# A change to a kernel

A Trainium2 kernel in raw Bass. Each change is traced through the code before it is run; then its result is given, and at the end why.

## The inputs

From the reference program:

~~~python
kernel_name = 'mk_adj_preln_d2_adj_r2_8e2663'
~~~

The reference program's inputs, by name, type and shape:

~~~text
x: float32 [128, 128, 128]
adj: float32 [128, 128]
L0_gnn_W1: float32 [128, 128]
L0_gnn_b1: float32 [128]
L0_gnn_W2: float32 [128, 128]
L0_gnn_b2: float32 [128]
L1_gnn_Wg0: float32 [128, 128]
L1_gnn_bg0: float32 [128]
L1_gnn_Wg1: float32 [128, 128]
L1_gnn_bg1: float32 [128]
L1_gnn_Wih: float32 [4, 512, 128]
L1_gnn_Whh: float32 [4, 512, 128]
L1_gnn_bih: float32 [4, 512]
L1_gnn_bhh: float32 [4, 512]
~~~

## The kernel

This version passes the check below. Parts that the changes do not touch are left out, as marked.

~~~python
from contextlib import ExitStack
import concourse.bass as bass
from concourse import mybir
F32 = mybir.dt.float32
ALU = mybir.AluOpType
ACT = mybir.ActivationFunctionType
AX_X = mybir.AxisListType.X
N = 128
NB = 128
CB = 4
CW = CB * N
GROUP = 4
GROUPS = NB // (CB * GROUP)
SKIPS = 4
GATES = 4
EPS = 1e-5
LOAD_PARTS = 8
STEPS = N - 2
LN_PER_STEP = 2
PLAIN_STEPS = STEPS - NB // LN_PER_STEP
SHIFTS = 16
LOCAL_PASSES = 2
PASSES = 1 + LOCAL_PASSES
HALF = N // 2
REFINEMENTS = 3
CLOSE = 2e-6
DEFLATED = 3.4e-7
BIG = 1e18
TINY = 1e-30
GATE_BLOCK = (0, 2, 1, 3)
GATE_FUNC = (ACT.Sigmoid, ACT.Tanh, ACT.Sigmoid, ACT.Sigmoid)
I_, G_, F_, O_ = range(4)
LSTM_BATCHES = {1: 4, 2: 8, 3: 8, 4: 16}
def gates_of(step):
    return [I_, G_, F_, O_] if step > 0 else [I_, G_, O_]
def lstm_plan():
    plan, units, gates, prods = {}, 0, 0, 0
    for p in range(1, SKIPS + 1):
        iters = NB // LSTM_BATCHES[p] // 2
        per_gates = 2 * sum(len(gates_of(s)) for s in range(p))
        per_prods = 2 * (p - 1)
        plan[p] = dict(iters=iters, units0=units, gates0=gates, prods0=prods,
                       units=2 * p, gates=per_gates, prods=per_prods)
        units += iters * 2 * p
        gates += iters * per_gates
        prods += iters * per_prods
    return plan, units
PLAN, UNITS = lstm_plan()
def unit_offsets(stream, step):
    gates = sum(2 * len(gates_of(s)) for s in range(step)) + stream * len(gates_of(step))
    prods = 2 * (step - 1) + stream if step > 0 else 0
    return 2 * step + stream, gates, prods
def build_program(nc, x, adj, W1, b1, W2, b2, Wg0, bg0, Wg1, bg1, Wih, Whh, bih, bhh, out):
    with ExitStack() as ctx:
        def sb(name, shape):
            return ctx.enter_context(nc.sbuf_tensor(name, shape, F32))
        def sem(name):
            return ctx.enter_context(nc.semaphore(name))
        X = sb("X", [N, NB * N])
        H = sb("H", [N, NB * N])
        gate_weights = sb("gate_weights", [N, 2 * SKIPS * GATES * N])
        ident = sb("ident", [N, N + 2])
        ones = sb("ones", [N, N])
        below = sb("below", [N, N])
        adj_s = sb("adj_s", [N, N])
        adj_T = sb("adj_T", [N, N])
        U = sb("U", [N, N])
        U_T = sb("U_T", [N, N])
# ... lines 69 to 72 left out
        bias_cols = sb("bias_cols", [N, 20])
# ... lines 74 to 80 left out
        sign_tmp = sb("sign_tmp", [N, 64])
# ... lines 82 to 88 left out
        def tile(width=N):
            taken[0] += width
            assert taken[0] <= 12 * CW
            return work[:, taken[0] - width:taken[0]]
# ... lines 93 to 99 left out
        Y, Y_T, LU, E = tile(), tile(), tile(), tile()
        pivots_v = pivots.rearrange("p (k s) -> p k s", s=SHIFTS)
        def slot(i):
            return work[:, i * CW:(i + 1) * CW]
        ln_slot = [slot(j) for j in range(GROUP)]
        slot_a = [slot(GROUP + j) for j in range(GROUP)]
        slot_b = [slot(2 * GROUP + j) for j in range(GROUP)]
        gate_slot = [[slot(6 * a + g) for g in range(4)] for a in range(2)]
        c_slot = [slot(6 * a + 4) for a in range(2)]
        h_slot = [slot(6 * a + 5) for a in range(2)]
        Xv = X[:, :].rearrange("p (b d) -> p b d", d=N)
        Hv = H[:, :].rearrange("p (b d) -> p b d", d=N)
        staged_weights = H[:, 0:2 * SKIPS * GATES * N].rearrange("p (m c) -> p m c", c=N)
        N_BLOCKS = 2 * SKIPS * GATES
        bank = [ctx.enter_context(nc.psum_tensor(f"bank{i}", [N, 512], F32)) for i in range(8)]
        p_x, p_row, p_prod, p_q = (bank[i][:, 0:N] for i in range(4))
        p_norm2, p_alpha = bank[2][:, N:N + 1], bank[4][:, 0:1]
        small_loaded, weights_loaded, x_loaded = sem("small_loaded"), sem("weights_loaded"), sem("x_loaded")
        stored, consts = sem("stored"), sem("consts")
        degree_psum, degree_ready, degree_root = sem("degree_psum"), sem("degree_ready"), sem("degree_root")
# ... lines 120 to 122 left out
        blocks_turned, blocks_copied = sem("blocks_turned"), sem("blocks_copied")
# ... lines 124 to 140 left out
        hidden_psum, hidden_ready, mlp_psum, mlp_ready = sem("hidden_psum"), sem("hidden_ready"), sem("mlp_psum"), sem("mlp_ready")
        back_psum, x1_ready, ln2_ready = sem("back_psum"), sem("x1_ready"), sem("ln2_ready")
        stats_ready = sem("stats_ready")
        z_psum, z_ready, g0_psum, g0_biased, g0_ready = sem("z_psum"), sem("z_ready"), sem("g0_psum"), sem("g0_biased"), sem("g0_ready")
        g1_psum, g1_ready, mix_psum, state_ready = sem("g1_psum"), sem("g1_ready"), sem("mix_psum"), sem("state_ready")
        gate_psum, gate_ready, c_ready, tanh_ready = sem("gate_psum"), sem("gate_ready"), sem("c_ready"), sem("tanh_ready")
        h_ready, cell_prod = sem("h_ready"), sem("cell_prod")
        h_copied, h_turned, result_ready = sem("h_copied"), sem("h_turned"), sem("result_ready")
        GATES_AHEAD, H_AHEAD, STATES_AHEAD, X1_AHEAD = 8, 2, GROUP, GROUP
        def rows4(a):
            return a.rearrange("p (b d) -> p b d", d=N)
        def windows(p, b0, step):
            return Hv[:, bass.ds(b0, LSTM_BATCHES[p]), step:step + p * (N // p - 1) + 1:p]
        def unit(t, p):
            nb, nw = LSTM_BATCHES[p], N // p
            return t[:, 0:nb * nw].rearrange("p (b w) -> p b w", w=nw)
        block = ctx.enter_context(nc.Block())
        @block.sync
        def _(sp):
            sp.dma_start(adj_s[:, :], adj).then_inc(small_loaded, 16)
            for i, a in enumerate((b1, b2, bg0, bg1)):
                sp.dma_start(bias_rows[16 + i:17 + i, :], a.rearrange("(o c) -> o c", o=1)).then_inc(weights_loaded, 16)
            sp.dma_start(bias_rows[0:16, :], bih.rearrange("p (g r) -> (p g) r", r=N)).then_inc(weights_loaded, 16)
            sp.dma_start(bias_rows2[:, :], bhh.rearrange("p (g r) -> (p g) r", r=N)).then_inc(weights_loaded, 16)
            for t, a in ((w1, W1), (w2, W2), (wg0, Wg0), (wg1, Wg1)):
                sp.dma_start(t[:, :], a).then_inc(weights_loaded, 16)
            sp.dma_start(staged_weights[:, 0:16, :], Wih.rearrange("p (g r) c -> r (p g) c", r=N)).then_inc(weights_loaded, 16)
            sp.dma_start(staged_weights[:, 16:32, :], Whh.rearrange("p (g r) c -> r (p g) c", r=N)).then_inc(weights_loaded, 16)
            part = NB // LOAD_PARTS
            for q in range(LOAD_PARTS):
                sp.dma_start(Xv[:, q * part:(q + 1) * part, :],
                             x[q * part:(q + 1) * part].rearrange("b n d -> n b d")).then_inc(x_loaded, 16)
            with sp.Fori(0, NB // CB) as c:
                sp.wait_ge(result_ready, c + 1)
                sp.dma_start(out[bass.ds(c * CB, CB)].rearrange("b n d -> n b d"),
                             Xv[:, bass.ds(c * CB, CB), :]).then_inc(stored, 16)
            sp.wait_ge(stored, 16 * (NB // CB))
        WEIGHT_LOADS = 16 * 12
        @block.gpsimd
        def _(gp):
            pool = nc.gpsimd
            pool.memset(ones[:, :], 1.0).then_inc(consts, 1)
            pool.memset(tiny_col, 1e-30).then_inc(consts, 1)
            pool.memset(eps_col, EPS).then_inc(consts, 1)
            pool.memset(ident[:, :], 0.0).then_inc(consts, 1)
            pool.memset(below[:, :], 1.0).then_inc(consts, 1)
            pool.iota(shift_index[:, :], [[1, SHIFTS]], base=1, channel_multiplier=0,
                      allow_small_or_imprecise_dtypes=True).then_inc(consts, 1)
            pool.iota(col_index[:, :], [[1, N]], base=0, channel_multiplier=0,
                      allow_small_or_imprecise_dtypes=True).then_inc(consts, 1)
            pool.iota(row_index, [[0, 1]], base=0, channel_multiplier=1,
                      allow_small_or_imprecise_dtypes=True).then_inc(consts, 1)
            gp.wait_ge(consts, 8)
            pool.affine_select(out=ident[:, 0:N], in_=ident[:, 0:N], compare_op=ALU.not_equal, fill=1.0,
                               base=0, pattern=[[-1, N]], channel_multiplier=1).then_inc(consts, 1)
            pool.affine_select(out=below[:, :], in_=below[:, :], compare_op=ALU.is_gt, fill=0.0,
                               base=0, pattern=[[-1, N]], channel_multiplier=1).then_inc(consts, 1)
            gp.wait_ge(ln1_done, NB)
            gp.wait_ge(vectors_ready, 1)
            for j in range(GROUP):
                pool.tensor_copy(ln_slot[j], H[:, j * CW:(j + 1) * CW]).then_inc(ln_slot_ready, 1)
            with gp.Fori(1, GROUPS) as g:
                for j in range(GROUP):
                    gp.wait_ge(agg_psum, g * GROUP + (j + 1 - GROUP))
                    pool.tensor_copy(ln_slot[j], H[:, bass.ds(g * (GROUP * CW) + j * CW, CW)]).then_inc(ln_slot_ready, 1)
            gp.wait_ge(h_ready, UNITS + H_AHEAD)
            for j in range(2):
                pool.tensor_copy(ln_slot[j], H[:, j * CW:(j + 1) * CW]).then_inc(h_copied, 1)
            with gp.Fori(1, NB // CB // 2) as c:
                for j in range(2):
                    gp.wait_ge(h_turned, c * 2 + (j - 1))
                    pool.tensor_copy(ln_slot[j], H[:, bass.ds(c * (2 * CW) + j * CW, CW)]).then_inc(h_copied, 1)
        @block.scalar
        def _(act):
            A_ = nc.scalar
            act.wait_ge(degree_ready, 1)
            A_.activation(small[:, 4:5], small[:, 3:4], ACT.Sqrt).then_inc(degree_root, 1)
            act.wait_ge(consts, 10)
            A_.copy(e_next, ident[:, 1:2]).then_inc(e_next_ready, 1)
            with act.Fori(0, STEPS) as k:
                act.wait_ge(x_col_ready, k + 1)
                A_.activation(x_diag, ident[:, 0:N], ACT.Copy, scale=x_col).then_inc(x_diag_ready, 1)
                A_.copy(e_now, ident[:, bass.ds(k + 1, 1)]).then_inc(columns_ready, 1)
                A_.copy(below_now, below[:, bass.ds(k + 1, 1)]).then_inc(columns_ready, 1)
                act.wait_ge(prod_ready, k + 1)
                A_.activation(small[:, 10:11], p_norm2, ACT.Sqrt, bias=tiny_col).then_inc(norm_ready, 1)
                act.wait_ge(next_row_psum, k + 1)
                A_.copy(next_row, p_row).then_inc(next_row_ready, 1)
                A_.copy(e_next, ident[:, bass.ds(k + 2, 1)]).then_inc(e_next_ready, 1)
            def ln_std():
                A_.activation(ln_var[:, :], ln_var[:, :], ACT.Sqrt, bias=eps_col, scale=1.0 / N).then_inc(ln_std_ready, 1)
            act.wait_ge(ln_var_ready, 1)
            ln_std()
            for m in range(N_BLOCKS // 4):
                act.wait_ge(blocks_turned, 4 * (m + 1))
                A_.copy(gate_weights[:, m * 512:(m + 1) * 512], bank[4 + m % 4][:, :]).then_inc(blocks_copied, 1)
            act.wait_ge(ln_scales, 2)
            with act.Fori(0, NB) as b:
                A_.activation(H[:, bass.ds(b * N, N)], X[:, bass.ds(b * N, N)], ACT.Relu,
                              bias=ln_shift[:, bass.ds(b, 1)], scale=ln_scale[:, bass.ds(b, 1)]).then_inc(ln1_done, 1)
            act.wait_ge(y_norm2, 1)
            A_.activation(small[:, 31:32], small[:, 30:31], ACT.Sqrt).then_inc(y_norm, 1)
            A_.copy(sign_tmp[:, 63:64], small[:, 30:31]).then_inc(gate_ready, GATES_AHEAD)
            A_.copy(sign_tmp[:, 62:63], small[:, 30:31]).then_inc(state_ready, STATES_AHEAD)
            A_.copy(sign_tmp[:, 61:62], small[:, 30:31]).then_inc(x1_ready, X1_AHEAD)
            act.wait_ge(vectors_ready, 1)
            with act.Fori(0, GROUPS) as g:
                for j in range(GROUP):
                    act.wait_ge(agg_psum, g * GROUP + (j + 1))
                    A_.copy(slot_a[j], bank[j][:, :]).then_inc(agg_ready, 1)
                for j in range(GROUP):
                    act.wait_ge(hidden_psum, g * GROUP + (j + 1))
                    A_.activation(slot_b[j], bank[4 + j][:, :], ACT.Relu, bias=b1_col).then_inc(hidden_ready, 1)
            act.wait_ge(ln_var_ready, 2)
            ln_std()
            act.wait_ge(ln_scales, 4)
            def normalise(g, j):
                for b in range(CB):
                    at = g * (GROUP * CB) + (j * CB + b)
                    last = A_.activation(ln_slot[j][:, b * N:(b + 1) * N], X[:, bass.ds(at * N, N)], ACT.Relu,
                                         bias=ln_shift[:, bass.ds(at, 1)], scale=ln_scale[:, bass.ds(at, 1)])
                last.then_inc(ln2_ready, 1)
            def second_layer(g, more):
                for j in range(GROUP):
                    act.wait_ge(g0_biased, g * GROUP + (j + 1))
                    A_.activation(slot_b[j], slot_b[j], ACT.Relu).then_inc(g0_ready, 1)
                if more:
                    for j in range(GROUP):
                        act.wait_ge(z_psum, g * GROUP + (j + 1))
                        normalise(g + 1, j)
                for j in range(GROUP):
                    act.wait_ge(mix_psum, g * GROUP + (j + 1))
                    A_.activation(H[:, bass.ds(g * (GROUP * CW) + j * CW, CW)], bank[4 + j][:, :], ACT.Relu).then_inc(state_ready, 1)
            for j in range(GROUP):
                normalise(0, j)
# ... lines 276 to 278 left out
            for p in range(1, SKIPS + 1):
                L = PLAN[p]
                with act.Fori(0, L['iters']) as it:
                    def gates(a, s):
                        u, g, _ = unit_offsets(a, s)
                        act.wait_ge(h_ready, it * L['units'] + (L['units0'] + u - 1 + H_AHEAD))
                        for n, gi in enumerate(gates_of(s)):
                            act.wait_ge(gate_psum, it * L['gates'] + (L['gates0'] + g + n + 1))
                            c = (p - 1) * GATES + GATE_BLOCK[gi]
                            A_.activation(unit(gate_slot[a][gi], p), unit(bank[4 * a + gi], p), GATE_FUNC[gi],
                                          bias=bias_cols[:, c:c + 1]).then_inc(gate_ready, 1)
                    def tanh_c(a, s):
                        u, _, _ = unit_offsets(a, s)
                        act.wait_ge(c_ready, it * L['units'] + (L['units0'] + u + 1))
                        A_.activation(unit(gate_slot[a][G_], p), unit(c_slot[a], p), ACT.Tanh).then_inc(tanh_ready, 1)
                    if p == 1:
                        gates(0, 0)
# ... lines 296 to 304 left out
        def _(pe):
            T = nc.tensor
            def mm(dst, lhsT, rhs, **kw):
                return T.matmul(dst, lhsT, rhs, start=kw.get("start", True), stop=kw.get("stop", True))
            pe.wait_ge(small_loaded, 16)
            pe.wait_ge(consts, 10)
            mm(bank[0][:, 0:1], adj_s[:, :], ones[:, 0:1]).then_inc(degree_psum, 1)
            pe.wait_ge(inv_root_ready, 1)
            mm(p_row, small[:, 6:7].to_broadcast([N, N]), ident[:, 0:N]).then_inc(inv_root_row, 1)
            pe.wait_ge(half_lap_ready, 1)
            T.transpose(p_x, B, ident[:, 0:N]).then_inc(half_lap_T, 1)
            with pe.Fori(0, STEPS) as k:
                pe.wait_ge(e_next_ready, k + 1)
                pe.wait_ge(x_col_ready, k + 1)
                mm(p_alpha, x_col.to_broadcast([N, N]), e_next).then_inc(alpha_psum, 1)
                pe.wait_ge(a_ready, k + 1)
                mm(bank[2][:, 0:N + 1], x_col.to_broadcast([N, N]), AX).then_inc(prod_ready, 1)
                mm(p_row, e_next.to_broadcast([N, N]), A).then_inc(next_row_psum, 1)
                pe.wait_ge(x_diag_ready, k + 1)
                mm(p_x, ones[:, :], x_diag).then_inc(x_row_ready, 1)
                pe.wait_ge(v_ready, k + 1)
                pe.wait_ge(q_ready, k + 1)
                mm(p_q, small[:, 14:15].to_broadcast([N, N]), Q_T).then_inc(vq_ready, 1)
            pe.wait_ge(tri_ready, 2)
            mm(p_x, ones[:, :], x_diag).then_inc(tri_rows, 1)
            mm(p_row, ones[:, :], Z).then_inc(tri_rows, 1)
            pe.wait_ge(setup_dve, 1)
            T.transpose(bank[4][:, 0:20], bias_rows[:, :], ident[0:20, 0:20]).then_inc(setup_pe, 1)
            T.transpose(bank[5][:, 0:N], adj_s[:, :], ident[:, 0:N]).then_inc(setup_pe, 1)
            pe.wait_ge(setup_dve, 2)
            mm(bank[6][:, 0:N], b2_col.to_broadcast([N, N]), ident[:, 0:N]).then_inc(setup_pe, 1)
            mm(bank[7][:, 0:N], bg1_col.to_broadcast([N, N]), ident[:, 0:N]).then_inc(setup_pe, 1)
            pe.wait_ge(setup_dve, 3)
            mm(bank[4][:, 0:N], ones[:, :], adj_T[:, :]).then_inc(setup_pe, 1)
            pe.wait_ge(setup_dve, 6)
            for m in range(N_BLOCKS):
                if m >= 16:
                    pe.wait_ge(blocks_copied, m // 4 - 3)
                T.transpose(bank[4 + m // 4 % 4][:, (m % 4) * N:(m % 4 + 1) * N], staged_weights[:, m, :],
                            ident[:, 0:N]).then_inc(blocks_turned, 1)
            pe.wait_ge(index_sum_ready, 1)
            mm(bank[2][:, 0:1], B, ones[:, 0:1]).then_inc(index_ready, 1)
            pe.wait_ge(y_ready, 1)
            T.transpose(p_x, Y_T, ident[:, 0:N]).then_inc(y_turned, 1)
            pe.wait_ge(y_copied, 1)
            mm(p_row, Q_T, Y).then_inc(qy_psum, 1)
            mm(p_prod, Y, Q_T).then_inc(qy_psum, 1)
            with pe.Fori(0, REFINEMENTS) as r:
                pe.wait_ge(u_ready, r + 1)
                pe.wait_ge(ut_ready, r + 1)
                mm(p_row, lap, U[:, :]).then_inc(lu_psum, 1)
                mm(p_x, U[:, :], U[:, :]).then_inc(gram_psum, 1)
                pe.wait_ge(lu_ready, r + 1)
                mm(p_prod, U[:, :], LU).then_inc(rayleigh_psum, 1)
                pe.wait_ge(lam_ready, r + 1)
                mm(p_q, small[:, 3:4].to_broadcast([N, N]), ident[:, 0:N]).then_inc(lam_row, 1)
                pe.wait_ge(e_ready, r + 1)
                mm(p_x, U_T[:, :], E).then_inc(correction_psum, 1)
                mm(p_row, E, U_T[:, :]).then_inc(correction_psum, 1)
            pe.wait_ge(signed_ready, 1)
            T.transpose(p_x, U_T[:, :], ident[:, 0:N]).then_inc(signed_turned, 1)
            def per_batch(dst, src, rhs):
                for b in range(CB):
                    last = mm(dst[:, b * N:(b + 1) * N], src[:, b * N:(b + 1) * N], rhs)
                return last
            pe.wait_ge(vectors_ready, 1)
            with pe.Fori(0, GROUPS) as g:
                def nth(j):
                    return g * GROUP + (j + 1)
# ... lines 374 to 376 left out
                for j in range(GROUP):
                    pe.wait_ge(agg_ready, nth(j))
                    pe.wait_ge(x1_ready, g * GROUP + (j + 1 - GROUP + X1_AHEAD))
                    mm(bank[4 + j][:, :], w1[:, :], slot_a[j]).then_inc(hidden_psum, 1)
                for j in range(GROUP):
                    pe.wait_ge(hidden_ready, nth(j))
                    per_batch(bank[j], slot_b[j], w2[:, :]).then_inc(mlp_psum, 1)
                for j in range(GROUP):
                    pe.wait_ge(mlp_ready, nth(j))
                    mm(bank[4 + j][:, :], U_T[:, :], slot_a[j]).then_inc(back_psum, 1)
            with pe.Fori(0, GROUPS) as g:
                def nth(j):
                    return g * GROUP + (j + 1)
                for j in range(GROUP):
                    pe.wait_ge(ln2_ready, nth(j))
                    per_batch(bank[j], ln_slot[j], adj_T[:, :]).then_inc(z_psum, 1)
                for j in range(GROUP):
                    pe.wait_ge(z_ready, nth(j))
                    pe.wait_ge(state_ready, g * GROUP + (j + 1 - GROUP + STATES_AHEAD))
                    mm(bank[4 + j][:, :], wg0[:, :], slot_a[j]).then_inc(g0_psum, 1)
                for j in range(GROUP):
                    pe.wait_ge(g0_ready, nth(j))
                    per_batch(bank[j], slot_b[j], wg1[:, :]).then_inc(g1_psum, 1)
                for j in range(GROUP):
                    pe.wait_ge(g1_ready, nth(j))
                    per_batch(bank[4 + j], slot_a[j], adj_T[:, :]).then_inc(mix_psum, 1)
            pe.wait_ge(state_ready, GROUPS * GROUP + STATES_AHEAD)
            for p in range(1, SKIPS + 1):
                L, nb = PLAN[p], LSTM_BATCHES[p]
                pe.wait_ge(h_ready, L['units0'] + H_AHEAD)
                with pe.Fori(0, L['iters']) as it:
                    for s in range(p):
                        for a in range(2):
                            u, g, _ = unit_offsets(a, s)
                            if s > 0:
                                pe.wait_ge(h_ready, it * L['units'] + (L['units0'] + u - 1 + H_AHEAD))
                            else:
                                behind = len(gates_of(p - 1)) if a == 0 else 0
                                pe.wait_ge(gate_ready, it * L['gates'] + (L['gates0'] + GATES_AHEAD - behind))
                            for gi in gates_of(s):
                                m = (p - 1) * GATES + GATE_BLOCK[gi]
                                w_in = gate_weights[:, m * N:(m + 1) * N]
                                w_state = gate_weights[:, (m + 16) * N:(m + 17) * N]
                                dst = unit(bank[4 * a + gi], p)
                                last = mm(dst, w_in, windows(p, it * (2 * nb) + a * nb, s), stop=(s == 0))
                                if s > 0:
                                    last = mm(dst, w_state, unit(h_slot[a], p), start=False)
                                last.then_inc(gate_psum, 1)
            def turn_back(j, copied, read):
                pe.wait_ge(h_copied, copied)
                if read is not None:
                    pe.wait_ge(result_ready, read)
                for b in range(CB):
                    last = mm(bank[j][:, b * N:(b + 1) * N], ln_slot[j][:, b * N:(b + 1) * N], ident[:, 0:N])
                last.then_inc(h_turned, 1)
            pe.wait_ge(h_ready, UNITS + H_AHEAD)
            for j in range(2):
                turn_back(j, j + 1, None)
            with pe.Fori(1, NB // CB // 2) as c:
                for j in range(2):
                    turn_back(j, c * 2 + (j + 1), c * 2 + (j - 1))
        @block.vector
        def _(dve):
            V = nc.vector
            done = [0]
            def then(ins):
                done[0] += 1
                ins.then_inc(dve_step, 1)
                dve.wait_ge(dve_step, done[0])
            def c(i):
                return small[:, i:i + 1]
            def stt(dst, in0, scalar, in1, op0, op1):
                return V.scalar_tensor_tensor(dst, in0, scalar, in1, op0, op1)
            def diagonal(dst, src):
                return V.tensor_tensor_reduce(scratch, src, ident[:, 0:N], 1.0, 0.0, ALU.mult, ALU.add, dst)
            dve.wait_ge(small_loaded, 16)
            dve.wait_ge(consts, 10)
            dve.wait_ge(degree_psum, 1)
            then(V.tensor_reduce(c(0), adj_s[:, :], AX_X, ALU.add))
# ... lines 456 to 459 left out
            then(stt(c(2), c(1), -1.0, c(0), ALU.mult, ALU.add))
            V.tensor_scalar(c(3), c(2), 1.0, None, ALU.add).then_inc(degree_ready, 1)
            dve.wait_ge(degree_root, 1)
            then(V.reciprocal(c(5), c(4)))
# ... lines 464 to 485 left out
                def ops(ins):
                    step[0] += 1
                    ins.then_inc(dve_step, 1)
                def after(n):
                    dve.wait_ge(dve_step, k * OPS + (before + n))
# ... lines 491 to 534 left out
            dve.wait_ge(a_ready, STEPS + 1)
            V.tensor_tensor(x_diag, ident[:, 0:N], A, ALU.mult).then_inc(tri_ready, 1)
            V.tensor_tensor(Z, ident[:, 1:N + 1], A, ALU.mult).then_inc(tri_ready, 1)
            def ln_variance():
                def half(i):
                    return ln_stats[:, i:6 * (NB - 1) + i + 1:6]
                then(V.tensor_tensor(ln_var[:, :], half(1), half(4), ALU.subtract))
                then(stt(ln_var[:, :], ln_var[:, :], N / 4.0, ln_var[:, :], ALU.mult, ALU.mult))
                then(V.tensor_tensor(ln_var[:, :], ln_var[:, :], half(2), ALU.add))
                then(V.tensor_tensor(ln_mean2[:, :], half(1), half(4), ALU.add))
                V.tensor_tensor(ln_var[:, :], ln_var[:, :], half(5), ALU.add).then_inc(ln_var_ready, 1)
            def ln_factors(n):
                dve.wait_ge(ln_std_ready, n)
                V.reciprocal(ln_scale[:, :], ln_var[:, :]).then_inc(ln_scales, 1)
                dve.wait_ge(ln_scales, 2 * n - 1)
                stt(ln_shift[:, :], ln_mean2[:, :], -0.5, ln_scale[:, :], ALU.mult, ALU.mult).then_inc(ln_scales, 1)
            ln_variance()
            dve.wait_ge(tri_rows, 2)
            then(V.tensor_copy(d_row, p_x))
            then(V.tensor_copy(e_row, p_row))
            ln_factors(1)
            dve.wait_ge(weights_loaded, WEIGHT_LOADS)
            V.tensor_tensor(bias_rows[0:16, :], bias_rows[0:16, :], bias_rows2[:, :], ALU.add).then_inc(setup_dve, 1)
            dve.wait_ge(setup_pe, 1)
            V.tensor_copy(bias_cols[:, :], bank[4][:, 0:20]).then_inc(setup_dve, 1)
            dve.wait_ge(setup_pe, 2)
            V.tensor_copy(adj_T[:, :], bank[5][:, 0:N]).then_inc(setup_dve, 1)
            dve.wait_ge(setup_pe, 4)
# ... lines 563 to 565 left out
            dve.wait_ge(setup_dve, 2)
            V.tensor_scalar(bg0_term[:, :], bank[4][:, 0:N], bg0_col, None, ALU.mult).then_inc(setup_dve, 1)
            then(stt(scratch, e_row, -1.0, e_row, ALU.mult, ALU.mult))
            then(V.tensor_scalar(neg_e2, scratch, 1e-30, None, ALU.subtract))
# ... lines 570 to 577 left out
            def nonzero_pivot(pivot):
                return V.tensor_scalar(pivot, pivot, TINY, None, ALU.add)
# ... lines 580 to 625 left out
                def then_pass(ins):
                    step[0] += 1
                    ins.then_inc(dve_step, 1)
                    dve.wait_ge(dve_step, ps * PASS_OPS + (pass0 - PASS_OPS + step[0]))
# ... lines 630 to 686 left out
            def s(a, b):
                return sign_tmp[:, a:b]
# ... lines 689 to 705 left out
            def choose(dst, tmp_, flag, yes, no):
                then(V.tensor_tensor(tmp_, yes, no, ALU.subtract))
                then(V.tensor_tensor(dst, tmp_, flag, ALU.mult))
                then(V.tensor_tensor(dst, dst, no, ALU.add))
# ... lines 710 to 721 left out
                def then_refine(ins):
                    step[0] += 1
                    ins.then_inc(dve_step, 1)
                    dve.wait_ge(dve_step, r * REFINE_OPS + (refine0 + step[0]))
# ... lines 726 to 758 left out
            def per_row(t):
                return t[:, :].unsqueeze(1).to_broadcast([N, CB, N])
# ... lines 761 to 777 left out
            with dve.Fori(0, GROUPS) as g:
# ... lines 779 to 784 left out
                for j in range(GROUP):
                    dve.wait_ge(g1_psum, g * GROUP + (j + 1))
                    V.tensor_tensor(rows4(slot_a[j]), rows4(bank[j][:, :]), per_row(bg1_row), ALU.add).then_inc(g1_ready, 1)
            for p in range(1, SKIPS + 1):
                L, nb = PLAN[p], LSTM_BATCHES[p]
                with dve.Fori(0, L['iters']) as it:
                    def cell_state(a, s_):
                        u, g, pr = unit_offsets(a, s_)
                        gates0 = L['gates0'] + GATES_AHEAD + g
                        i_, g_, f_, o_ = (unit(t, p) for t in gate_slot[a])
                        c_ = unit(c_slot[a], p)
                        dve.wait_ge(gate_ready, it * L['gates'] + (gates0 + 2))
                        if s_ == 0:
                            V.tensor_tensor(c_, i_, g_, ALU.mult).then_inc(c_ready, 1)
                            return
                        V.tensor_tensor(i_, i_, g_, ALU.mult).then_inc(cell_prod, 1)
                        dve.wait_ge(gate_ready, it * L['gates'] + (gates0 + 3))
                        V.tensor_tensor(f_, f_, c_, ALU.mult).then_inc(cell_prod, 1)
                        dve.wait_ge(cell_prod, it * (2 * L['prods']) + 2 * (L['prods0'] + pr + 1))
                        V.tensor_tensor(c_, i_, f_, ALU.add).then_inc(c_ready, 1)
                    def hidden_state(a, s_):
                        u, _, _ = unit_offsets(a, s_)
                        dve.wait_ge(tanh_ready, it * L['units'] + (L['units0'] + u + 1))
                        dst = unit(h_slot[a], p) if s_ < p - 1 else windows(p, it * (2 * nb) + a * nb, p - 1)
                        V.tensor_tensor(dst, unit(gate_slot[a][O_], p), unit(gate_slot[a][G_], p), ALU.mult).then_inc(h_ready, 1)
                    if p == 1:
                        cell_state(0, 0)
                        cell_state(1, 0)
                        hidden_state(0, 0)
                        hidden_state(1, 0)
                    else:
# ... lines 816 to 819 left out
            with dve.Fori(0, NB // CB // 2) as it:
                for j in range(2):
                    chunk_ = X[:, bass.ds(it * (2 * CW) + j * CW, CW)]
                    dve.wait_ge(h_turned, it * 2 + (j + 1))
                    V.tensor_tensor(chunk_, chunk_, bank[j][:, :], ALU.add).then_inc(result_ready, 1)
_INS = ['x', 'adj', 'L0_gnn_W1', 'L0_gnn_b1', 'L0_gnn_W2', 'L0_gnn_b2', 'L1_gnn_Wg0', 'L1_gnn_bg0', 'L1_gnn_Wg1',
        'L1_gnn_bg1', 'L1_gnn_Wih', 'L1_gnn_Whh', 'L1_gnn_bih', 'L1_gnn_bhh']
_OUTS = [((NB, N, N), 'float32')]
def kernel(**inputs):
# ... lines 829 to 834 left out
    for name in _INS:
        a = _np.ascontiguousarray(inputs[name])
        arrays[f"in_{name}_dram"] = a
        args.append(nc.dram_tensor(f"in_{name}_dram", a.shape, _mybir.dt.from_np(a.dtype), kind="ExternalInput").ap())
    for i, (shape, dtype) in enumerate(_OUTS):
        dt = _mybir.dt.from_np(_np.dtype(dtype))
        args.append(nc.dram_tensor(f"out_{i}_dram", shape, dt, kind="ExternalOutput").ap())
# ... lines 842 to 845 left out
~~~

## The check

Each version is built for the chip and then run in the instruction-level simulator with its race detector on. The run must end, and the outputs must be finite and agree with the reference within bounds. A version can fail by a data race, a semaphore race, a deadlock, NaN or inf, wrong values, a read of memory that it has not written, or a refusal by the build. The simulator fills memory that was never written with NaN and refuses most reads of bytes that still belong to an earlier tile.

## Change 1, to the kernel above

~~~diff
--- before.py
+++ after.py
@@ -2,6 +2,8 @@
 import concourse.bass as bass
 from concourse import mybir
 F32 = mybir.dt.float32
+F16 = mybir.dt.float16
+I32 = mybir.dt.int32
 ALU = mybir.AluOpType
 ACT = mybir.ActivationFunctionType
 AX_X = mybir.AxisListType.X
@@ -31,6 +33,11 @@
 GATE_FUNC = (ACT.Sigmoid, ACT.Tanh, ACT.Sigmoid, ACT.Sigmoid)
 I_, G_, F_, O_ = range(4)
 LSTM_BATCHES = {1: 4, 2: 8, 3: 8, 4: 16}
+LO_SCALE = 2048.0
+WEIGHT_TOP = 2.0 ** 14
+EXPONENT_BITS = 0x7F800000
+SPLIT_BLOCKS = 2 * (SKIPS - 1) * GATES
+SPLIT = SPLIT_BLOCKS * N
 def gates_of(step):
     return [I_, G_, F_, O_] if step > 0 else [I_, G_, O_]
 def lstm_plan():
@@ -58,7 +65,10 @@
             return ctx.enter_context(nc.semaphore(name))
         X = sb("X", [N, NB * N])
         H = sb("H", [N, NB * N])
-        gate_weights = sb("gate_weights", [N, 2 * SKIPS * GATES * N])
+        gate_weights = sb("gate_weights", [N, GATES * N])
+        split_weights = ctx.enter_context(nc.sbuf_tensor("split_weights", [N, 3 * SPLIT], F16))
+        w_hi, w_lo, w_hi_small = (split_weights[:, i * SPLIT:(i + 1) * SPLIT] for i in range(3))
+        ident16 = ctx.enter_context(nc.sbuf_tensor("ident16", [N, 2 * N], F16))
         ident = sb("ident", [N, N + 2])
         ones = sb("ones", [N, N])
         below = sb("below", [N, N])
@@ -106,11 +116,16 @@
         slot_b = [slot(2 * GROUP + j) for j in range(GROUP)]
         gate_slot = [[slot(6 * a + g) for g in range(4)] for a in range(2)]
         c_slot = [slot(6 * a + 4) for a in range(2)]
-        h_slot = [slot(6 * a + 5) for a in range(2)]
+        h_slot = [slot(6 * a + 5).bitcast(F16) for a in range(2)]
+        w_max, w_max2, w_root, w_power, w_scale, w_descale = (sign_tmp[:, i:i + 1] for i in range(52, 58))
         Xv = X[:, :].rearrange("p (b d) -> p b d", d=N)
-        Hv = H[:, :].rearrange("p (b d) -> p b d", d=N)
+        H16 = H[:, :].bitcast(F16)
+        Hv = H16.rearrange("p (b k t) -> p b k t", k=2, t=N)
         staged_weights = H[:, 0:2 * SKIPS * GATES * N].rearrange("p (m c) -> p m c", c=N)
-        N_BLOCKS = 2 * SKIPS * GATES
+        used_blocks = [m for m in range(2 * SKIPS * GATES) if not SKIPS * GATES <= m < SKIPS * GATES + GATES]
+        N_BLOCKS = len(used_blocks)
+        scaled_weights = H[:, NB * N - SPLIT:]
+        squares = H[:, 2 * SKIPS * GATES * N:2 * SKIPS * GATES * N + SPLIT]
         bank = [ctx.enter_context(nc.psum_tensor(f"bank{i}", [N, 512], F32)) for i in range(8)]
         p_x, p_row, p_prod, p_q = (bank[i][:, 0:N] for i in range(4))
         p_norm2, p_alpha = bank[2][:, N:N + 1], bank[4][:, 0:1]
@@ -144,13 +159,15 @@
         z_psum, z_ready, g0_psum, g0_biased, g0_ready = sem("z_psum"), sem("z_ready"), sem("g0_psum"), sem("g0_biased"), sem("g0_ready")
         g1_psum, g1_ready, mix_psum, state_ready = sem("g1_psum"), sem("g1_ready"), sem("mix_psum"), sem("state_ready")
         gate_psum, gate_ready, c_ready, tanh_ready = sem("gate_psum"), sem("gate_ready"), sem("c_ready"), sem("tanh_ready")
-        h_ready, cell_prod = sem("h_ready"), sem("cell_prod")
-        h_copied, h_turned, result_ready = sem("h_copied"), sem("h_turned"), sem("result_ready")
+        h_ready, cell_prod, product_ready, hi_ready = sem("h_ready"), sem("cell_prod"), sem("product_ready"), sem("hi_ready")
+        squares_ready, w_max_ready, w_max_row, w_max2_ready = sem("squares_ready"), sem("w_max_ready"), sem("w_max_row"), sem("w_max2_ready")
+        w_root_ready, w_scale_ready, weights_scaled, weights_split = sem("w_root_ready"), sem("w_scale_ready"), sem("weights_scaled"), sem("weights_split")
+        h_turned, result_ready = sem("h_turned"), sem("result_ready")
         GATES_AHEAD, H_AHEAD, STATES_AHEAD, X1_AHEAD = 8, 2, GROUP, GROUP
         def rows4(a):
             return a.rearrange("p (b d) -> p b d", d=N)
-        def windows(p, b0, step):
-            return Hv[:, bass.ds(b0, LSTM_BATCHES[p]), step:step + p * (N // p - 1) + 1:p]
+        def windows(p, b0, step, part):
+            return Hv[:, bass.ds(b0, LSTM_BATCHES[p]), part, step:step + p * (N // p - 1) + 1:p]
         def unit(t, p):
             nb, nw = LSTM_BATCHES[p], N // p
             return t[:, 0:nb * nw].rearrange("p (b w) -> p b w", w=nw)
@@ -195,6 +212,19 @@
                                base=0, pattern=[[-1, N]], channel_multiplier=1).then_inc(consts, 1)
             pool.affine_select(out=below[:, :], in_=below[:, :], compare_op=ALU.is_gt, fill=0.0,
                                base=0, pattern=[[-1, N]], channel_multiplier=1).then_inc(consts, 1)
+            gp.wait_ge(consts, 10)
+            pool.tensor_copy(ident16[:, 0:N], ident[:, 0:N]).then_inc(consts, 1)
+            pool.tensor_scalar(ident16[:, N:2 * N], ident[:, 0:N], 1.0 / LO_SCALE, None, ALU.mult).then_inc(consts, 1)
+            gp.wait_ge(weights_loaded, WEIGHT_LOADS)
+            half, first, per = SPLIT // 2, GATES * N, SKIPS * GATES * N
+            for i in range(2):
+                w = H[:, i * per + first:(i + 1) * per]
+                pool.tensor_tensor(squares[:, i * half:(i + 1) * half], w, w, ALU.mult).then_inc(squares_ready, 1)
+            gp.wait_ge(weights_scaled, SPLIT_BLOCKS // 4)
+            pool.tensor_copy(w_hi, scaled_weights).then_inc(weights_split, 1)
+            gp.wait_ge(weights_split, 1)
+            pool.tensor_tensor(w_lo, scaled_weights, w_hi, ALU.subtract).then_inc(weights_split, 1)
+            pool.tensor_scalar(w_hi_small, w_hi, 1.0 / LO_SCALE, None, ALU.mult).then_inc(weights_split, 1)
             gp.wait_ge(ln1_done, NB)
             gp.wait_ge(vectors_ready, 1)
             for j in range(GROUP):
@@ -203,13 +233,6 @@
                 for j in range(GROUP):
                     gp.wait_ge(agg_psum, g * GROUP + (j + 1 - GROUP))
                     pool.tensor_copy(ln_slot[j], H[:, bass.ds(g * (GROUP * CW) + j * CW, CW)]).then_inc(ln_slot_ready, 1)
-            gp.wait_ge(h_ready, UNITS + H_AHEAD)
-            for j in range(2):
-                pool.tensor_copy(ln_slot[j], H[:, j * CW:(j + 1) * CW]).then_inc(h_copied, 1)
-            with gp.Fori(1, NB // CB // 2) as c:
-                for j in range(2):
-                    gp.wait_ge(h_turned, c * 2 + (j - 1))
-                    pool.tensor_copy(ln_slot[j], H[:, bass.ds(c * (2 * CW) + j * CW, CW)]).then_inc(h_copied, 1)
         @block.scalar
         def _(act):
             A_ = nc.scalar
@@ -231,9 +254,19 @@
                 A_.activation(ln_var[:, :], ln_var[:, :], ACT.Sqrt, bias=eps_col, scale=1.0 / N).then_inc(ln_std_ready, 1)
             act.wait_ge(ln_var_ready, 1)
             ln_std()
+            act.wait_ge(w_max2_ready, 1)
+            A_.activation(w_root, w_max2, ACT.Sqrt).then_inc(w_root_ready, 1)
+            act.wait_ge(w_scale_ready, 1)
             for m in range(N_BLOCKS // 4):
                 act.wait_ge(blocks_turned, 4 * (m + 1))
-                A_.copy(gate_weights[:, m * 512:(m + 1) * 512], bank[4 + m % 4][:, :]).then_inc(blocks_copied, 1)
+                if m == 0:
+                    A_.copy(gate_weights[:, :], bank[4][:, :]).then_inc(blocks_copied, 1)
+                else:
+                    A_.activation(scaled_weights[:, (m - 1) * 512:m * 512], bank[4 + m % 4][:, :], ACT.Copy,
+                                  scale=w_scale).then_inc(blocks_copied, 1)
+            act.wait_ge(blocks_copied, N_BLOCKS // 4)
+            A_.copy(sign_tmp[:, 58:59], w_root).then_inc(weights_scaled, SPLIT_BLOCKS // 4)
+            act.wait_ge(weights_split, 2)
             act.wait_ge(ln_scales, 2)
             with act.Fori(0, NB) as b:
                 A_.activation(H[:, bass.ds(b * N, N)], X[:, bass.ds(b * N, N)], ACT.Relu,
@@ -286,7 +319,8 @@
                             act.wait_ge(gate_psum, it * L['gates'] + (L['gates0'] + g + n + 1))
                             c = (p - 1) * GATES + GATE_BLOCK[gi]
                             A_.activation(unit(gate_slot[a][gi], p), unit(bank[4 * a + gi], p), GATE_FUNC[gi],
-                                          bias=bias_cols[:, c:c + 1]).then_inc(gate_ready, 1)
+                                          bias=bias_cols[:, c:c + 1],
+                                          scale=1.0 if p == 1 else w_descale).then_inc(gate_ready, 1)
                     def tanh_c(a, s):
                         u, _, _ = unit_offsets(a, s)
                         act.wait_ge(c_ready, it * L['units'] + (L['units0'] + u + 1))
@@ -328,6 +362,8 @@
             pe.wait_ge(tri_ready, 2)
             mm(p_x, ones[:, :], x_diag).then_inc(tri_rows, 1)
             mm(p_row, ones[:, :], Z).then_inc(tri_rows, 1)
+            pe.wait_ge(w_max_ready, 1)
+            mm(p_q, w_max.to_broadcast([N, N]), ident[:, 0:N]).then_inc(w_max_row, 1)
             pe.wait_ge(setup_dve, 1)
             T.transpose(bank[4][:, 0:20], bias_rows[:, :], ident[0:20, 0:20]).then_inc(setup_pe, 1)
             T.transpose(bank[5][:, 0:N], adj_s[:, :], ident[:, 0:N]).then_inc(setup_pe, 1)
@@ -340,7 +376,7 @@
             for m in range(N_BLOCKS):
                 if m >= 16:
                     pe.wait_ge(blocks_copied, m // 4 - 3)
-                T.transpose(bank[4 + m // 4 % 4][:, (m % 4) * N:(m % 4 + 1) * N], staged_weights[:, m, :],
+                T.transpose(bank[4 + m // 4 % 4][:, (m % 4) * N:(m % 4 + 1) * N], staged_weights[:, used_blocks[m], :],
                             ident[:, 0:N]).then_inc(blocks_turned, 1)
             pe.wait_ge(index_sum_ready, 1)
             mm(bank[2][:, 0:1], B, ones[:, 0:1]).then_inc(index_ready, 1)
@@ -400,6 +436,17 @@
                 for j in range(GROUP):
                     pe.wait_ge(g1_ready, nth(j))
                     per_batch(bank[4 + j], slot_a[j], adj_T[:, :]).then_inc(mix_psum, 1)
+            def three_passes(dst, m, hi, lo, first, last, lo_count=None):
+                cols = slice(m * N, (m + 1) * N)
+                mm(dst, w_lo[:, cols], hi, start=first, stop=False)
+                mm(dst, w_hi[:, cols], hi, start=False, stop=False)
+                if lo_count is not None:
+                    pe.wait_ge(h_ready, lo_count)
+                ins = mm(dst, w_hi_small[:, cols], lo, start=False, stop=last)
+                if last:
+                    ins.then_inc(gate_psum, 1)
+            pe.wait_ge(weights_split, 3)
+            pe.wait_ge(consts, 12)
             pe.wait_ge(state_ready, GROUPS * GROUP + STATES_AHEAD)
             for p in range(1, SKIPS + 1):
                 L, nb = PLAN[p], LSTM_BATCHES[p]
@@ -408,33 +455,40 @@
                     for s in range(p):
                         for a in range(2):
                             u, g, _ = unit_offsets(a, s)
+                            state_before = it * L['units'] + (L['units0'] + u - 1 + H_AHEAD)
                             if s > 0:
-                                pe.wait_ge(h_ready, it * L['units'] + (L['units0'] + u - 1 + H_AHEAD))
+                                pe.wait_ge(hi_ready, it * L['units'] + (L['units0'] + u - 1))
                             else:
                                 behind = len(gates_of(p - 1)) if a == 0 else 0
                                 pe.wait_ge(gate_ready, it * L['gates'] + (L['gates0'] + GATES_AHEAD - behind))
-                            for gi in gates_of(s):
-                                m = (p - 1) * GATES + GATE_BLOCK[gi]
-                                w_in = gate_weights[:, m * N:(m + 1) * N]
-                                w_state = gate_weights[:, (m + 16) * N:(m + 17) * N]
+                            for n, gi in enumerate(gates_of(s)):
                                 dst = unit(bank[4 * a + gi], p)
-                                last = mm(dst, w_in, windows(p, it * (2 * nb) + a * nb, s), stop=(s == 0))
+                                if p == 1:
+                                    w_in = gate_weights[:, GATE_BLOCK[gi] * N:(GATE_BLOCK[gi] + 1) * N]
+                                    mm(dst, w_in, rows4(H[:, bass.ds(it * (2 * CW) + a * CW, CW)])).then_inc(gate_psum, 1)
+                                    continue
+                                m = (p - 2) * GATES + GATE_BLOCK[gi]
+                                x_hi, x_lo = (windows(p, it * (2 * nb) + a * nb, s, k) for k in range(2))
+                                three_passes(dst, m, x_hi, x_lo, True, s == 0)
                                 if s > 0:
-                                    last = mm(dst, w_state, unit(h_slot[a], p), start=False)
-                                last.then_inc(gate_psum, 1)
-            def turn_back(j, copied, read):
-                pe.wait_ge(h_copied, copied)
+                                    h_hi, h_lo = (unit(h_slot[a][:, k * CW:(k + 1) * CW], p) for k in range(2))
+                                    three_passes(dst, m + SPLIT_BLOCKS // 2, h_hi, h_lo, False, True,
+                                                 state_before if n == 0 else None)
+            def turn_back(c, j, read):
                 if read is not None:
                     pe.wait_ge(result_ready, read)
                 for b in range(CB):
-                    last = mm(bank[j][:, b * N:(b + 1) * N], ln_slot[j][:, b * N:(b + 1) * N], ident[:, 0:N])
+                    at = c * (2 * CB) + (j * CB + b)
+                    dst = bank[j][:, b * N:(b + 1) * N]
+                    mm(dst, H16[:, bass.ds(at * (2 * N), N)], ident16[:, 0:N], stop=False)
+                    last = mm(dst, H16[:, bass.ds(at * (2 * N) + N, N)], ident16[:, N:2 * N], start=False)
                 last.then_inc(h_turned, 1)
             pe.wait_ge(h_ready, UNITS + H_AHEAD)
             for j in range(2):
-                turn_back(j, j + 1, None)
+                turn_back(0, j, None)
             with pe.Fori(1, NB // CB // 2) as c:
                 for j in range(2):
-                    turn_back(j, c * 2 + (j + 1), c * 2 + (j - 1))
+                    turn_back(c, j, c * 2 + (j - 1))
         @block.vector
         def _(dve):
             V = nc.vector
@@ -553,6 +607,15 @@
             then(V.tensor_copy(d_row, p_x))
             then(V.tensor_copy(e_row, p_row))
             ln_factors(1)
+            dve.wait_ge(squares_ready, 2)
+            V.tensor_reduce(w_max, squares, AX_X, ALU.max).then_inc(w_max_ready, 1)
+            dve.wait_ge(w_max_row, 1)
+            then(V.tensor_reduce(w_max2, p_q, AX_X, ALU.max))
+            V.tensor_scalar(w_max2, w_max2, TINY, None, ALU.max).then_inc(w_max2_ready, 1)
+            dve.wait_ge(w_root_ready, 1)
+            then(V.tensor_scalar(w_power.bitcast(I32), w_root.bitcast(I32), EXPONENT_BITS, None, ALU.bitwise_and))
+            then(V.tensor_scalar(w_descale, w_power, 1.0 / WEIGHT_TOP, None, ALU.mult))
+            V.reciprocal(w_scale, w_descale).then_inc(w_scale_ready, 1)
             dve.wait_ge(weights_loaded, WEIGHT_LOADS)
             V.tensor_tensor(bias_rows[0:16, :], bias_rows[0:16, :], bias_rows2[:, :], ALU.add).then_inc(setup_dve, 1)
             dve.wait_ge(setup_pe, 1)
@@ -805,8 +868,16 @@
                     def hidden_state(a, s_):
                         u, _, _ = unit_offsets(a, s_)
                         dve.wait_ge(tanh_ready, it * L['units'] + (L['units0'] + u + 1))
-                        dst = unit(h_slot[a], p) if s_ < p - 1 else windows(p, it * (2 * nb) + a * nb, p - 1)
-                        V.tensor_tensor(dst, unit(gate_slot[a][O_], p), unit(gate_slot[a][G_], p), ALU.mult).then_inc(h_ready, 1)
+                        o_, tanh_ = unit(gate_slot[a][O_], p), unit(gate_slot[a][G_], p)
+                        if s_ < p - 1:
+                            hi, lo = (unit(h_slot[a][:, k * CW:(k + 1) * CW], p) for k in range(2))
+                        else:
+                            hi, lo = (windows(p, it * (2 * nb) + a * nb, p - 1, k) for k in range(2))
+                        stt(o_, o_, LO_SCALE, tanh_, ALU.mult, ALU.mult).then_inc(product_ready, 1)
+                        dve.wait_ge(product_ready, it * L['units'] + (L['units0'] + u + 1))
+                        V.tensor_scalar(hi, o_, 1.0 / LO_SCALE, None, ALU.mult).then_inc(hi_ready, 1)
+                        dve.wait_ge(hi_ready, it * L['units'] + (L['units0'] + u + 1))
+                        stt(lo, hi, -LO_SCALE, o_, ALU.mult, ALU.add).then_inc(h_ready, 1)
                     if p == 1:
                         cell_state(0, 0)
                         cell_state(1, 0)
~~~

### Trace

1. The hunks in order.
- Constants: F16, I32, LO_SCALE 2048, WEIGHT_TOP 2^14, SPLIT_BLOCKS = 2·3·4 = 24, SPLIT = 3072.
- Buffers: `gate_weights` shrinks to 512 columns; `split_weights` [128, 9216] fp16 and `ident16` [128, 256] fp16 are added.
- Views: `h_slot` and H become fp16 hi/lo pairs; `w_max`…`w_descale` take `sign_tmp` columns 52..57; `used_blocks` has 28 entries; `scaled_weights` and `squares` lie in H.
- Semaphores: ten are added and `h_copied` is removed.
- GpSimd: consts 11 and 12, squares, the weight split; the final H copies go.
- ScalarE: root, scaled evacuation, `scale=w_descale`.
- PE: `w_max` row into bank 3, 28 transposes, three-pass gates, direct `turn_back`.
- DVE: scale computation, three-op `hidden_state`.

2. Space. Growth per partition is 18432 + 512 + 2048 − 16384 = 4608 bytes. Several allocations are left out, so no total can be formed. X and H take 128 KiB and work 24 KiB, against about 208 KiB usable according to the Trainium skill's SBUF page.

3. Do the regions inside H collide? Staged weights are columns 0..4095, squares 4096..7167, scaled 13312..16383: disjoint. Pool squares read 512..2047 and 2560..4095, 1536 columns each, so squares is filled fully. `used_blocks` is 0..15 and 20..31. Transpose group m=0 is blocks 0..3, the p=1 input weights. Groups 1..6 fill scaled blocks 0..23: 12 input blocks for p=2..4, then 12 state blocks. The later index `m + SPLIT_BLOCKS // 2` is m+12, which matches.

4. Can layer-norm 1 overwrite H too early? ScalarE waits `blocks_turned` 28 and `weights_split` 2 before writing H. The second split increment is `w_lo`, the last reader of `scaled_weights`; `w_hi_small` reads only `w_hi`, complete after `gp.wait_ge(weights_split, 1)`. Squares was consumed by DVE before `w_max_ready`, an ancestor of `w_scale_ready`. Closed by `act.wait_ge(weights_split, 2)`.

5. Does the startup chain deadlock? DVE passes `ln_factors(1)`, using only `ln_std_ready` 1, which ScalarE gives before its new wait. Pool gives squares 2 after 12 loads (192). DVE gives `w_max_ready`; PE, just past `tri_rows`, gives `w_max_row`; DVE gives `w_max2_ready`; ScalarE the root; DVE `w_scale_ready`; then `setup_dve` proceeds and PE transposes. ScalarE evacuates groups 0..6. PE's wait for m=16 is 1 and for m=24 is 3, both reachable. ScalarE waits `blocks_copied` 7 and adds 6 to `weights_scaled`; Pool waits for 6. No cycle.

6. Consts reach 10 as before; increments 11 and 12 follow `gp.wait_ge(consts, 10)`, so older waits for 10 keep their meaning. PE waits 12 before `ident16`.

7. Scale numerics. The matmul of broadcast `w_max` with the identity puts every partition's maximum in each row of bank 3. Bank 3's previous reader is finished before `tri_ready`, and the DVE read precedes later `lam_row`. After root and exponent mask, `w_power` is a power of two not above the root, so scaled weights stay below about 2^15, within fp16. The mask is an int32-view bitwise op; the Trainium skill's operand page says an immediate there is a raw 32-bit pattern. Each dependent DVE op is separated by `then`. Legal and exact.

8. Are columns 52..57 of `sign_tmp` preserved until the LSTM? Printed writers use 58, 61, 62 and 63. The body using `s(a, b)` is left out, so its columns are not known.

9. p=1, it=0, a=0: PE reads fp32 H columns 0..511 into banks 0, 1 and 3. `hidden_state` overwrites the same bytes as batches 0..3, hi and lo. Can the write beat the reads? It waits `tanh_ready`; ScalarE issues tanh after gates i, g, o, each waiting its `gate_psum`, and ScalarE is FIFO. Last trip it=15, a=1 covers batches 124..127, so every fp16 position is written before p=2.

10. p=2, it=0: units0 is 32. s=1, a=0 has u=2; `hi_ready` must reach 33, unit 32 counted as one, which is u−1 = 1 past units0. `hi_ready` has no head start, and the formula drops H_AHEAD. The lo wait is `h_ready` 32+1+2 = 35, before the first `w_hi_small` pass; later gates follow in PE order. For p=4, it=3, s=3, a=1: units0 112, u=7, `hi_ready` 24+112+6 = 142, while the final unit gives 144. Consistent.

11. Does PE, released earlier by hi, overwrite a bank still being read? `hi_ready` follows `product_ready`, which follows tanh, behind all of that unit's ScalarE gate reads. Does ScalarE overwrite o or tanh while lo is still computed? Its `gates` waits on `h_ready`, incremented by the lo op, the last reader of `o_`. DVE read-after-write on `o_` and hi is closed by the `product_ready` and `hi_ready` waits at u+1.

12. Slots: `h_slot` is 1024 fp16; hi 0..511, lo 512..1023. p=2 and p=4 use 512 columns, p=3 336. The hi write at step s trails all of that step's gate matmuls through tanh, so no PE read is open.

13. Accumulation: for s=0, `start=True` once, three passes, one increment. For s>0, six matmuls, start only on the first, one increment on the last. PSUM is w·x at scale; `w_hi/2048 · lo` restores the lo weight. `w_descale` is applied for p≥2. About 22 bits survive, near fp32.

14. `turn_back`: fp16 lhsT at a register offset, fp16 identities 1 and 1/2048. The stationary operand is now dynamically addressed, where the old code staged it through Pool. The Trainium skill does not restrict register addresses for LDWEIGHTS, and only one operand of the pair is dynamic. The removed `h_copied` wait is replaced by `h_ready` 146 before it; `result_ready` c·2+j−1 still guards each bank's reuse: for c=1, j=0 it needs 1. Start clears the bank's bits, but earlier 128-column blocks are already complete, so nothing is lost.

15. Weighing: no ordering, deadlock or value fault was found. The remaining risks are builder acceptance of the dynamic lhsT, the space total, and left-out `sign_tmp` columns. The riskiest new access is PE reading `h_lo`, closed by `pe.wait_ge(h_ready, lo_count)`. The forecast is that it passes.

Verdict before the run: it passes the check (chance of passing: 80 in 100).

### Result

The version passed the check.

## Why change 1 passed

A near version deadlocked:

~~~text
DeadlockException: Deadlock detected!
simulate(): machine quiescent with 54 timeline(s) still parked — deadlock:
  core 0 I-1099: parked on SemWait { wait: SyncWait { sync_type: semaphore, id: 113, ant_name: Some("setup_dve"), wait_mode: sem_ge_imm, wait_value: Some(1), wait_reg: None }, receive_overhead_ns: 29 }
  core 0 I-119: parked on SemWait { wait: SyncWait { sync_type: semaphore, id: 201, ant_name: Some("weights_scaled"), wait_mode: sem_ge_imm, wait_value: Some(6), wait_reg: None }, receive_overhead_ns: 35 }
~~~

From that version to this one:

~~~diff
--- before.py
+++ after.py
@@ -363,4 +363,6 @@
             mm(p_x, ones[:, :], x_diag).then_inc(tri_rows, 1)
             mm(p_row, ones[:, :], Z).then_inc(tri_rows, 1)
+            pe.wait_ge(w_max_ready, 1)
+            mm(p_q, w_max.to_broadcast([N, N]), ident[:, 0:N]).then_inc(w_max_row, 1)
             pe.wait_ge(setup_dve, 1)
             T.transpose(bank[4][:, 0:20], bias_rows[:, :], ident[0:20, 0:20]).then_inc(setup_pe, 1)
@@ -371,6 +373,4 @@
             pe.wait_ge(setup_dve, 3)
             mm(bank[4][:, 0:N], ones[:, :], adj_T[:, :]).then_inc(setup_pe, 1)
-            pe.wait_ge(w_max_ready, 1)
-            mm(p_q, w_max.to_broadcast([N, N]), ident[:, 0:N]).then_inc(w_max_row, 1)
             pe.wait_ge(setup_dve, 6)
             for m in range(N_BLOCKS):
~~~

The place most easily broken is the startup handshake between PE and DVE. DVE needs the maximum across partitions: it gives `w_max_ready`, then stops at `dve.wait_ge(w_max_row, 1)`. Only later does it reach the `bias_rows` add, whose `.then_inc(setup_dve, 1)` is the first `setup_dve` increment.

So PE must issue the `w_max` matmul before `pe.wait_ge(setup_dve, 1)`, as this version does just after the two `tri_rows` matmuls. That gives DVE `w_max_row`, then `w_max2_ready`, the root, `w_scale_ready` and the bias add.

The near version issued the matmul only after `setup_dve` waits for 1, 2 and 3. PE then waited for `setup_dve`, DVE for `w_max_row`: a cycle. The message shows a wait for `setup_dve` 1, which by its value is likely PE's, and one for `weights_scaled` 6, which is Pool's. Pool is a downstream victim, because ScalarE stops at `act.wait_ge(w_max2_ready, 1)` and never adds 6. The DVE and ScalarE waits are not among the printed lines.

The rule, that a wait blocks what follows it in one engine's stream, is read from the code and confirmed by the message. The pass shows the simulator only; a chip run is not run.

The trace in hindsight. Step 5 decided it: it ran the chain through `w_max_row` to `w_scale_ready` and the setup, and found no cycle. The near version's deadlock is exactly that chain broken. Step 15 ranked the `h_lo` read as riskiest instead.

Two false steps. In step 5: "using only `ln_std_ready` 1". `ln_factors(1)` also waits `ln_scales` 1, which DVE's own reciprocal has just incremented, so the conclusion stands. Step 10 puts the lo wait "before the first `w_hi_small` pass": it stands before the first such pass on the state, while that gate's `w_hi_small` pass on `x_lo` has already been issued, covered by `pe.wait_ge(h_ready, L['units0'] + H_AHEAD)`.

Step 8 left its question open on omitted lines. Steps 9, 11 and 12 rest partly on the omitted ScalarE order of o-gate and tanh, and step 7 on the omitted reader of `p_q`. The pass settles, for the builder and simulator, the space total, the register-addressed stationary operand and the `sign_tmp` columns.

To carry over. When a change adds a cross-engine round trip inside a startup sequence, list on each engine what stands before its new wait and before its new increment, and check that the increment is not placed behind a wait that the other engine satisfies only after its own new wait.
